# A change to a kernel

A Trainium2 kernel in Tile. Each change is traced through the code before it is run; then its result is given, and at the end why.

## The inputs

From the reference program:

~~~python
kernel_name = 'mk_decoder_preln_d1_seqx_r8_c8e0a4'
~~~

The reference program's inputs, by name, type and shape:

~~~text
x: float32 [32, 128, 128]
ctx_768: float32 [32, 128, 96]
L0_attn_Wh: float32 [128, 128]
L0_attn_bh: float32 [128]
L0_attn_Wq: float32 [128, 128]
L0_attn_bq: float32 [128]
L0_attn_Wk: float32 [128, 128]
L0_attn_bk: float32 [128]
L0_attn_Wv: float32 [128, 128]
L0_attn_bv: float32 [128]
L0_attn_beta: float32 [128]
L0_attn_ln_w: float32 [128]
L0_attn_ln_b: float32 [128]
L0_attn_Wo: float32 [128, 128]
L0_attn_bo: float32 [128]
L0_xattn_Wq: float32 [128, 1024]
L0_xattn_Wk: float32 [96, 1024]
L0_xattn_Wv: float32 [96, 1024]
L0_xattn_Wo: float32 [1024, 128]
L0_xattn_bo: float32 [128]
L0_ffn_gate_w: float32 [128, 8]
L0_ffn_sh_gate: float32 [128, 256]
L0_ffn_sh_up: float32 [128, 256]
L0_ffn_sh_down: float32 [256, 128]
L0_ffn_rt_gate: float32 [8, 128, 256]
L0_ffn_rt_up: float32 [8, 128, 256]
L0_ffn_rt_down: float32 [8, 256, 128]
~~~

## The kernel

This version passes the check below. Parts that the changes do not touch are left out, as marked.

~~~python
from contextlib import ExitStack
import concourse.bass as bass
import concourse.tile as tile
from concourse import mybir
from concourse.masks import make_identity, make_upper_triangular
from concourse._compat import with_exitstack
F32 = mybir.dt.float32
I32 = mybir.dt.int32
U32 = mybir.dt.uint32
AF = mybir.ActivationFunctionType
ALU = mybir.AluOpType
AX = mybir.AxisListType
P = 128
EPS = 1e-5
class InTurn:
    def __init__(self, tc, engine):
        self.tc, self.engine, self.on, self.last = tc, engine, False, None
    def __getattr__(self, name):
        def issue(*operands, **more):
            make = getattr(self.engine, name)
            if not self.on:
                return make(*operands, **more)
            if self.last is None:
                self.last = make(*operands, **more)
            else:
                with self.tc.issue_after(self.last.ins):
                    self.last = make(*operands, **more)
            return self.last
        return issue
@with_exitstack
def kernel_body(
    ctx: ExitStack,
    tc: tile.TileContext,
    x: bass.AP,
    enc: bass.AP,
    a_wh: bass.AP,
    a_bh: bass.AP,
    a_wq: bass.AP,
    a_bq: bass.AP,
    a_wk: bass.AP,
    a_bk: bass.AP,
    a_wv: bass.AP,
    a_bv: bass.AP,
    a_beta: bass.AP,
    a_lnw: bass.AP,
    a_lnb: bass.AP,
    a_wo: bass.AP,
    a_bo: bass.AP,
    c_wq: bass.AP,
    c_wk: bass.AP,
    c_wv: bass.AP,
    c_wo: bass.AP,
    c_bo: bass.AP,
    gate_w: bass.AP,
    sh_gate: bass.AP,
    sh_up: bass.AP,
    sh_down: bass.AP,
    rt_gate: bass.AP,
    rt_up: bass.AP,
    rt_down: bass.AP,
    out: bass.AP,
):
    nc = tc.nc
    B, S, D = x.shape
    DE = enc.shape[2]
    INNER = c_wq.shape[1]
    NE, _, FF = rt_gate.shape
    HA = 16
    DA = D // HA
    HX = 16
    DH = INNER // HX
    NJ = INNER // P
    GT = 4
    NG = B // GT
    GW = GT * S
    NC = FF // P
    CAP = B * S
    NT = B * S // P + NE - 1
    WROW = 2 * FF
    XROW = D + 4
    QSCALE = 1.0 / float(DH) ** 0.5
    const = ctx.enter_context(tc.tile_pool(name="const", bufs=1))
    small = ctx.enter_context(tc.tile_pool(name="small", bufs=4))
    ps_big = ctx.enter_context(
        tc.tile_pool(name="ps_big", bufs=1, space=bass.MemoryType.PSUM)
    )
    dram = ctx.enter_context(
        tc.tile_pool(name="dram", bufs=1, space=bass.MemoryType.DRAM)
    )
    ps_mm = ctx.enter_context(
        tc.tile_pool(name="ps_mm", bufs=6, space=bass.MemoryType.PSUM)
    )
    def big(name):
        return ps_big.tile([P, 2, 512], F32, tag="big", name=name)
    def bank(name):
        return ps_mm.tile([P, 512], F32, tag="mm", name=name)
    xg = []
    def load_x(g):
        t = const.tile([P, GT, D], F32, tag=f"x{g}", name=f"x{g}")
        nc.sync.dma_start(
            out=t, in_=x[g * GT : (g + 1) * GT].rearrange("b s d -> s b d")
        )
        xg.append(t)
    load_x(0)
    load_x(1)
    ident = const.tile([P, P], F32, tag="ident", name="ident")
# ... lines 107 to 112 stand in the diff
    make_upper_triangular(nc, before, 1.0, diag=False)
    zero8 = const.tile([P, NE], F32, tag="zero8", name="zero8")
    nc.gpsimd.memset(zero8, 0.0)
    region = const.tile([P, NE], F32, tag="region", name="region")
    for e in range(NE):
        nc.gpsimd.memset(region[:, e : e + 1], float(e * CAP))
    fill = const.tile([P, CAP // P], F32, tag="fill", name="fill")
    nc.gpsimd.iota(
        fill,
        [[P, CAP // P]],
        base=0,
        channel_multiplier=0,
        allow_small_or_imprecise_dtypes=True,
    )
    tileno = const.tile([P, NT], F32, tag="tileno", name="tileno")
    nc.gpsimd.iota(
        tileno,
        [[1, NT]],
        base=0,
        channel_multiplier=0,
        allow_small_or_imprecise_dtypes=True,
    )
    rank = const.tile([P, NE], F32, tag="rank", name="rank")
    for e in range(NE):
        nc.gpsimd.memset(rank[:, e : e + 1], float(NE - e))
    hsel = const.tile([P, HA], F32, tag="hsel", name="hsel")
    hmask = const.tile([P, D + HA], F32, tag="hmask", name="hmask")
    second_part = ctx.enter_context(ExitStack())
    pb = second_part.enter_context(tc.tile_pool(name="pb", bufs=3))
    pe = second_part.enter_context(tc.tile_pool(name="pe", bufs=2))
    pq = second_part.enter_context(tc.tile_pool(name="pq", bufs=8))
    first_part = ctx.enter_context(ExitStack())
    wa = first_part.enter_context(tc.tile_pool(name="wa", bufs=1))
    wq_a = wa.tile([P, D], F32, tag="wq_a", name="wq_a")
    wkv_a = wa.tile([P, 2 * D], F32, tag="wkv_a", name="wkv_a")
    bkv_r = wa.tile([P, 2 * D], F32, tag="bkv_r", name="bkv_r")
# ... lines 149 to 153 left out
    def column(src, name, queue):
        t = wa.tile([P, 1], F32, tag=name, name=name)
        queue.dma_start(out=t, in_=src.rearrange("(p o) -> p o", o=1))
# ... lines 157 to 159 left out
    def load_e(g):
        if g < NG:
# ... lines 162 to 167 left out
    wk_x = const.tile([DE, INNER], F32, tag="wk_x", name="wk_x")
# ... lines 169 to 180 left out
    def late_constants():
        nc.vector.tensor_reduce(
            hsel, ident.rearrange("p (i h) -> p h i", h=HA), AX.X, ALU.add
        )
        nc.vector.tensor_copy(
            hmask.rearrange("p (i h) -> p i h", h=HA),
            hsel.unsqueeze(1).to_broadcast([P, DA + 1, HA]),
        )
        nc.vector.tensor_tensor(hb_c, bh_c, beta_c, ALU.add)
    wq_x = const.tile([P, INNER], F32, tag="wq_x", name="wq_x")
    nc.sync.dma_start(out=wq_x, in_=c_wq)
    wv_x = const.tile([DE, INNER], F32, tag="wv_x", name="wv_x")
    nc.sync.dma_start(out=wv_x, in_=c_wv)
    wo_x = const.tile([P, NJ, D], F32, tag="wo_x", name="wo_x")
    nc.sync.dma_start(out=wo_x, in_=c_wo.rearrange("(j p) d -> p j d", p=P))
    bo_x = const.tile([P, D], F32, tag="bo_x", name="bo_x")
    nc.sync.dma_start(out=bo_x, in_=c_bo.partition_broadcast(P))
    load_e(1)
    for g in range(2, NG):
        load_x(g)
    gw_f = const.tile([P, NE], F32, tag="gw_f", name="gw_f")
    nc.sync.dma_start(out=gw_f, in_=gate_w)
    wg_f = const.tile([P, FF], F32, tag="wg_f", name="wg_f")
    wu_f = const.tile([P, FF], F32, tag="wu_f", name="wu_f")
    wd_f = const.tile([P, NC, D], F32, tag="wd_f", name="wd_f")
    wall = dram.tile([NE * P, WROW], F32, tag="wall", name="wall")
    NROW = NE * CAP + 8 * P
    xsort = dram.tile([NROW, XROW], F32, tag="xsort", name="xsort")
    ytok = dram.tile([B * S + 8 * P, D], F32, tag="ytok", name="ytok")
    pa = first_part.enter_context(tc.tile_pool(name="pa", bufs=2))
    def load_ffn():
        nc.sync.dma_start(out=wg_f, in_=sh_gate)
        nc.sync.dma_start(out=wu_f, in_=sh_up)
        nc.sync.dma_start(out=wd_f, in_=sh_down.rearrange("(c p) h -> p c h", p=P))
        nc.sync.dma_start(out=wall[:, 0:FF], in_=rt_gate.rearrange("e h i -> (e h) i"))
        nc.sync.dma_start(
            out=wall[:, FF : 2 * FF], in_=rt_up.rearrange("e h i -> (e h) i")
        )
    zeros = const.tile([P, 4, XROW], F32, tag="zeros", name="zeros")
    nc.gpsimd.memset(zeros, 0.0)
    nc.gpsimd.memset(zeros[:, :, D], 1.0e6)
    nobody = const.tile([P, 8], F32, tag="nobody", name="nobody")
    nc.gpsimd.iota(
        nobody,
        [[P, 8]],
        base=B * S,
# ... lines 227 to 229 left out
    tokno = const.tile([P, NG, GT], F32, tag="tokno", name="tokno")
    nc.gpsimd.iota(
        tokno,
        [[GT * S, NG], [S, GT]],
        base=0,
# ... lines 235 to 237 left out
    cleared_by = []
    def clear_sorted(g):
        n = GT * S
        first = [e * CAP + g * n for e in range(NE)]
        if g == NG - 1:
            first += range(NE * CAP, NROW, n)
        for r in first:
            ins = nc.sync.dma_start(
                out=xsort[r : r + n].rearrange("(p k) d -> p k d", p=P), in_=zeros
            )
            for put in sorted_by:
                tc.declare_no_dep(ins.ins, put.ins, reason="those rows lie in front")
            cleared_by.append(ins)
    def unordered(ins, done, why):
        for other in done:
            tc.declare_no_dep(ins.ins, other.ins, reason=why)
        done.append(ins)
    sorted_by, stored_by = [], []
    last = {}
    pe_, dve, act_, pool_ = (
        InTurn(tc, e) for e in (nc.tensor, nc.vector, nc.scalar, nc.gpsimd)
    )
    def statistics(src, name):
        stats = small.tile([P, GT, 6], F32, tag="stats", name=f"st_{name}")
        mv = small.tile([P, GT, 2], F32, tag="mv", name=f"mv_{name}")
# ... lines 263 to 265 left out
        var = small.tile([P, GT], F32, tag="var", name=f"var_{name}")
        dve.tensor_scalar(var, mv[:, :, 1], EPS, None, ALU.add)
        rstd = small.tile([P, GT], F32, tag="rstd", name=f"rstd_{name}")
        pool_.tensor_tensor(rstd, var, nhalf, ALU.pow)
        return mv, rstd
    def normalized(src, of, pool, name):
        mv, rstd = of
        xn = pool.tile([P, GT, D], F32, tag="xn", name=f"xn_{name}")
        for t in range(GT):
            dve.tensor_scalar(
# ... lines 276 to 279 left out
                ALU.subtract,
                ALU.mult,
            )
        return xn
    def transposed(src, n, rows, name):
        ps = bank(name)
        for t in range(n):
            pe_.transpose(ps[0:rows, t * P : (t + 1) * P], src[:, t, :], ident)
        return ps
    W = D + HA
    def attention(g):
        xr = xg[g]
        yield "S"
        of = statistics(xr, f"a{g}")
        yield "M"
        xn = normalized(xr, of, pa, f"a{g}")
        yield "P"
        ps = transposed(xn, GT, P, f"xnTp_a{g}")
        yield "E"
        xnT = pa.tile([P, GW], F32, tag="xnT", name=f"xnT_a{g}")
        act_.copy(xnT, ps)
        kv = pa.tile([P, GT, 2 * D + HA], F32, tag="kv", name=f"kv_a{g}")
        pool_.memset(kv[:, :, 2 * D : 2 * D + HA], 1.0)
        yield "P"
        kvps = []
        for a in range(2):
            kvp = bank(f"kvp{g}_{a}").rearrange("p (t c) -> p t c", t=2)
            for t in range(2):
                rows = slice((2 * a + t) * S, (2 * a + t + 1) * S)
# ... lines 309 to 313 left out
        pe_.matmul(qp, lhsT=wq_a, rhs=xnT, start=True, stop=True)
# ... lines 315 to 376 left out
        of = statistics(att, f"n{g}")
# ... lines 378 to 381 left out
        hp = bank(f"hp{g}")
        pe_.matmul(hp, lhsT=wh_a, rhs=xnT, start=True, stop=True)
        yield "E"
        lnT = pa.tile([P, GW], F32, tag="lnT", name=f"lnT{g}")
        act_.activation(lnT, lnp, AF.Identity, bias=lnb_c, scale=lnw_c)
        gT = pa.tile([P, GW], F32, tag="gT", name=f"gT{g}")
        dve.scalar_tensor_tensor(gT, hp, hb_c, lnT, ALU.add, ALU.mult)
        yield "P"
        op = bank(f"op{g}")
        op4 = op.rearrange("p (t c) -> p t c", t=GT)
        for t in range(GT):
            pe_.matmul(
                op4[:, t, :],
                lhsT=gT[:, t * S : (t + 1) * S],
# ... lines 396 to 399 left out
        yield "E"
        ob = pa.tile([P, GT, D], F32, tag="ob", name=f"ob{g}")
        dve.tensor_tensor(
            ob, op4, bo_a.unsqueeze(1).to_broadcast([P, GT, D]), ALU.add
        )
        dve.scalar_tensor_tensor(xr, ob, 0.0, xr, ALU.max, ALU.add)
    x3T = {}
    onehot = const.tile([P, NG, GT, NE], F32, tag="onehot", name="onehot")
    counted = {"n": region}
    steps = [(g, s, b) for g in range(NG) for s in range(2) for b in range(GT)]
    eT_of, xnT_of, qk_of = {}, {}, {}
    def encoder(g, evict):
        eT = pe.tile([DE, GW], F32, tag="eT", name=f"eT{g}")
# ... lines 413 to 415 left out
    def prologue(g):
        xr = xg[g]
        yield "S"
        of = statistics(xr, f"b{g}")
        yield "M"
        xn = normalized(xr, of, pe, f"b{g}")
        pool_.tensor_tensor(
            xr, xr, bo_x.unsqueeze(1).to_broadcast([P, GT, D]), ALU.add
        )
        yield "P"
# ... lines 426 to 428 left out
        yield "E"
        if g not in eT_of:
            eT_of[g] = pe.tile([DE, GW], F32, tag="eT", name=f"eT{g}")
            dve.tensor_copy(eT_of[g], ep[0:DE, :])
            load_e(g + 2)
        xnT_of[g] = pe.tile([P, GW], F32, tag="xnT", name=f"xnT_b{g}")
        act_.copy(xnT_of[g], xp)
    def keys(g, s, j, evict):
        cols = slice((4 * s + j) * P, (4 * s + j + 1) * P)
        t = pq.tile([P, 2, GW], F32, tag="qk", name=f"qk{g}_{s}_{j}")
        kp = bank(f"xkp{g}_{s}_{j}")
        pe_.matmul(kp, lhsT=wk_x[:, cols], rhs=eT_of[g], start=True, stop=True)
        evict(t[:, 1, :], kp)
        qk_of[g, s, j] = t
    def queries(g, s, j):
        cols = slice((4 * s + j) * P, (4 * s + j + 1) * P)
        qp = bank(f"xqp{g}_{s}_{j}")
        pe_.matmul(qp, lhsT=wq_x[:, cols], rhs=xnT_of[g], start=True, stop=True)
        act_.activation(qk_of[g, s, j][:, 0, :], qp, AF.Copy, scale=QSCALE)
    v_of, pr_of, sums_of, prT_of, oT_of = {}, {}, {}, {}, {}
    def values(k):
        g, s, b = steps[k]
        vp = bank(f"vp{k}")
        pe_.matmul(
            vp,
            lhsT=eT_of[g][:, b * S : (b + 1) * S],
            rhs=wv_x[:, s * 512 : (s + 1) * 512],
            start=True,
            stop=True,
        )
        v_of[k] = pb.tile([P, 512], F32, tag="v", name=f"v{k}")
        dve.tensor_copy(v_of[k], vp)
    def scores(k):
        g, s, b = steps[k]
        rows = slice(b * S, (b + 1) * S)
        sc = big(f"sc{k}")
        for j in range(4):
            for p in range(2):
                half = slice(p * DH, (p + 1) * DH)
                last["PE"] = pe_.matmul(
                    sc[:, p, j * P : (j + 1) * P],
                    lhsT=qk_of[g, s, j][half, 0, rows],
                    rhs=qk_of[g, s, j][half, 1, rows],
                    start=True,
                    stop=True,
                )
        nmax = small.tile([P, 8], F32, tag="nmax", name=f"nmax{k}")
        dve.tensor_reduce(
            nmax,
            sc.rearrange("p a (j k) -> p (a j) k", j=4),
            AX.X,
            ALU.max,
            negate=True,
        )
        pr = pb.tile([P, 2, 4, P], F32, tag="pr", name=f"pr{k}")
        sums = small.tile([P, 8], F32, tag="sums", name=f"sums{k}")
        for p in range(2):
            for j in range(4):
                last["ACT"] = act_.activation(
                    pr[:, p, j, :],
                    sc[:, p, j * P : (j + 1) * P],
                    AF.Exp,
                    bias=nmax[:, 4 * p + j : 4 * p + j + 1],
                    accum_out=sums[:, 4 * p + j : 4 * p + j + 1],
                )
        pr_of[k], sums_of[k] = pr, sums
    def divide(k):
        pr = pr_of[k].rearrange("p a j k -> p (a j) k")
        rs = small.tile([P, 8], F32, tag="rs", name=f"rs{k}")
        dve.reciprocal(rs, sums_of.pop(k))
        pool_.tensor_tensor(
            pr, pr, rs.unsqueeze(2).to_broadcast([P, 8, P]), ALU.mult
        )
    def turn(k):
        pr = pr_of.pop(k)
        prT = pb.tile([P, 2, 512], F32, tag="prT", name=f"prT{k}")
        dve.tensor_copy(prT[:, 0, :], transposed(pr[:, 0], 4, P, f"prTa{k}"))
        act_.copy(prT[:, 1, :], transposed(pr[:, 1], 4, P, f"prTb{k}"))
        prT_of[k] = prT
    def mix(k):
        av = bank(f"avp{k}")
        v, prT = v_of.pop(k), prT_of.pop(k)
        for j in range(4):
            for p in range(2):
                h = 2 * j + p
                pe_.matmul(
                    av[p * DH : (p + 1) * DH, j * P : (j + 1) * P],
                    lhsT=v[:, h * DH : (h + 1) * DH],
                    rhs=prT[:, p, j * P : (j + 1) * P],
                    start=True,
                    stop=True,
                )
        oT_of[k] = pb.tile([P, 4, S], F32, tag="oT", name=f"oT{k}")
        dve.tensor_copy(oT_of[k].rearrange("p j s -> p (j s)"), av)
    def project(k):
        g, s, b = steps[k]
        oT, xr = oT_of.pop(k), xg[g]
        yp = bank(f"xyp{k}")
        for j in range(4):
            pe_.matmul(
                yp[:, 0:D],
                lhsT=oT[:, j, :],
                rhs=wo_x[:, 4 * s + j, :],
                start=(j == 0),
                stop=(j == 3),
            )
        dve.tensor_tensor(xr[:, b, :], yp[:, 0:D], xr[:, b, :], ALU.add)
    def router(g):
        if g < NG - 1:
            yield "E"
            yield "E"
            yield "E"
        yield "S"
        of = statistics(xg[g], f"c{g}")
        yield "M"
        x3 = normalized(xg[g], of, pe, f"c{g}")
        yield "P"
        ps = transposed(x3, GT, P, f"x3Tp{g}")
        yield "E"
        xt = const.tile([P, GW], F32, tag=f"x3T{g}", name=f"x3T{g}")
        act_.copy(xt, ps)
        x3T[g] = xt
        yield "P"
        lp = bank(f"lp{g}")
        for t in range(GT):
            pe_.matmul(
                lp[:, t * NE : (t + 1) * NE],
                lhsT=xt[:, t * S : (t + 1) * S],
                rhs=gw_f,
                start=True,
                stop=True,
            )
        yield "E"
        lg = small.tile([P, GT, NE], F32, tag="lg", name=f"lg{g}")
        dve.tensor_copy(lg.rearrange("p t e -> p (t e)"), lp[:, 0 : GT * NE])
        top = small.tile([P, GT], F32, tag="top", name=f"top{g}")
        dve.tensor_reduce(top, lg, AX.X, ALU.max)
        eq = small.tile([P, GT, NE], F32, tag="eq", name=f"eq{g}")
        dve.tensor_tensor(
            eq, lg, top.unsqueeze(2).to_broadcast([P, GT, NE]), ALU.is_equal
        )
        rk = small.tile([P, GT, NE], F32, tag="rk", name=f"rk{g}")
        dve.tensor_tensor(
            rk, eq, rank.unsqueeze(1).to_broadcast([P, GT, NE]), ALU.mult
        )
        first = small.tile([P, GT], F32, tag="first", name=f"first{g}")
        dve.tensor_reduce(first, rk, AX.X, ALU.max)
        oh = onehot[:, g]
        dve.tensor_tensor(
# ... lines 578 to 614 stand in the diff
        score = small.tile([P, GT], F32, tag="score", name=f"score{g}")
        dve.reciprocal(score, en1)
        xs = pe.tile([P, GT, XROW], F32, tag="xs", name=f"xs{g}")
        pool_.memset(xs[:, :, D:XROW], 0.0)
        dve.tensor_copy(xs[:, :, D], tokno[:, g])
        dve.tensor_tensor(
# ... lines 621 to 626 stand in the diff
                out_offset=bass.IndirectOffsetOnAxis(ap=row[:, t : t + 1], axis=0),
                in_=xs[:, t, :],
# ... lines 629 to 634 stand in the diff
    def place(*which):
        for at in which:
            for one in list(beside):
                if one[0] == at:
                    one[0] = next(one[1], None)
                    if one[0] is None:
                        beside.remove(one)
                        if one[2] is not None:
                            begin(one[2]())
    begin(attention(0), lambda: prologue(0))
    place("S")
    late_constants()
    tick = 0
    while beside and 0 not in xnT_of:
        place("M", "P")
        if tick == 0:
            encoder(0, act_.copy)
            begin(attention(1), lambda: prologue(1))
        else:
            k = tick - 1
            keys(0, k // 4, k % 4, act_.copy)
        place("E", "S")
        tick += 1
    for k in range(tick - 1, 8):
        keys(0, k // 4, k % 4, act_.copy)
    for j in range(4):
# ... lines 661 to 941 stand in the diff
    "L0_attn_Wv", "L0_attn_bv", "L0_attn_beta", "L0_attn_ln_w", "L0_attn_ln_b",
    "L0_attn_Wo", "L0_attn_bo",
    "L0_xattn_Wq", "L0_xattn_Wk", "L0_xattn_Wv", "L0_xattn_Wo", "L0_xattn_bo",
    "L0_ffn_gate_w", "L0_ffn_sh_gate", "L0_ffn_sh_up", "L0_ffn_sh_down",
    "L0_ffn_rt_gate", "L0_ffn_rt_up", "L0_ffn_rt_down",
]
_OUTS = [((32, 128, 128), "float32")]
def kernel(**inputs):
    import numpy as _np
    import concourse.bacc as _bacc
    import concourse.tile as _tile
    from concourse import mybir as _mybir
    from concourse.bass_utils import run_bass_kernel_spmd as _run
    nc = _bacc.Bacc("TRN2", target_bir_lowering=False, num_devices=1)
    arrays, args = {}, []
    for name in _INS:
        a = _np.ascontiguousarray(inputs[name])
        arrays[f"in_{name}_dram"] = a
        args.append(nc.dram_tensor(f"in_{name}_dram", a.shape, _mybir.dt.from_np(a.dtype), kind="ExternalInput").ap())
    for i, (shape, dtype) in enumerate(_OUTS):
        dt = _mybir.dt.from_np(_np.dtype(dtype))
        args.append(nc.dram_tensor(f"out_{i}_dram", shape, dt, kind="ExternalOutput").ap())
    with _tile.TileContext(nc) as tc:
        kernel_body(tc, *args)
    r = _run(nc, [arrays], core_ids=[0])
    got = tuple(r.results[0][f"out_{i}_dram"] for i in range(len(_OUTS)))
    return got[0]
~~~

## The check

Each version is built for the chip and then run in the instruction-level simulator with its race detector on. The run must end, and the outputs must be finite and agree with the reference within bounds. A version can fail by a data race, a semaphore race, a deadlock, NaN or inf, wrong values, a read of memory that it has not written, or a refusal by the build. The simulator fills memory that was never written with NaN and refuses most reads of bytes that still belong to an earlier tile. Tile gives a tile its slot at its first write; tiles of one tag take their slots in the order in which the code first writes them, while other ready work may be reordered; a deadlock over slots is found when the kernel is built.

## Change 1, to the kernel above

~~~diff
--- before.py
+++ after.py
@@ -107,6 +107,8 @@
     make_identity(nc, ident)
     nhalf = const.tile([P, GT], F32, tag="nhalf", name="nhalf")
     nc.gpsimd.memset(nhalf, -0.5)
+    inv_e = const.tile([P, GT], F32, tag="inv_e", name="inv_e")
+    nc.gpsimd.memset(inv_e, 0.36787944117144233)
     onesP = const.tile([P, P], F32, tag="onesP", name="onesP")
     nc.gpsimd.memset(onesP, 1.0)
     before = const.tile([P, P], F32, tag="before", name="before")
@@ -578,37 +580,7 @@
             oh, rk, first.unsqueeze(2).to_broadcast([P, GT, NE]), ALU.is_equal
         )
         en = small.tile([P, GT], F32, tag="en", name=f"en{g}")
-        act_.activation(en, top, AF.Exp, scale=-1.0)
-        yield "P"
-        ohf = oh.rearrange("p t e -> p (t e)")
-        cp = bank(f"cp{g}")
-        pe_.matmul(cp[:, 0 : GT * NE], lhsT=before, rhs=ohf, start=True, stop=True)
-        pe_.matmul(
-            cp[:, GT * NE : 2 * GT * NE], lhsT=onesP, rhs=ohf, start=True, stop=True
-        )
-        yield "E"
-        base = small.tile([P, GT + 1, NE], F32, tag="base", name=f"base{g}")
-        dve.tensor_copy(base[:, 0, :], counted["n"])
-        for t in range(GT):
-            dve.tensor_tensor(
-                base[:, t + 1, :],
-                base[:, t, :],
-                cp[:, (GT + t) * NE : (GT + t + 1) * NE],
-                ALU.add,
-            )
-        counted["n"] = base[:, GT, :]
-        pos = small.tile([P, GT, NE], F32, tag="pos", name=f"pos{g}")
-        dve.tensor_tensor(
-            pos,
-            base[:, 0:GT, :],
-            cp[:, 0 : GT * NE].rearrange("p (t e) -> p t e", e=NE),
-            ALU.add,
-        )
-        dve.tensor_tensor(pos, pos, oh, ALU.mult)
-        rowno = small.tile([P, GT], F32, tag="rowno", name=f"rowno{g}")
-        dve.tensor_reduce(rowno, pos, AX.X, ALU.add)
-        row = small.tile([P, GT], U32, tag="row", name=f"row{g}")
-        dve.tensor_copy(row, rowno)
+        pool_.tensor_tensor(en, inv_e, top, ALU.pow)
         yield "M"
         en1 = small.tile([P, GT], F32, tag="en1", name=f"en1{g}")
         dve.tensor_scalar(en1, en, 1.0, None, ALU.add)
@@ -621,6 +593,36 @@
             xs[:, :, 0:D], x3, score.unsqueeze(2).to_broadcast([P, GT, D]), ALU.mult
         )
         yield "P"
+        ohf = oh.rearrange("p t e -> p (t e)")
+        cp = bank(f"cp{g}")
+        pe_.matmul(cp[:, 0 : GT * NE], lhsT=before, rhs=ohf, start=True, stop=True)
+        pe_.matmul(
+            cp[:, GT * NE : 2 * GT * NE], lhsT=onesP, rhs=ohf, start=True, stop=True
+        )
+        yield "E"
+        base = small.tile([P, GT + 1, NE], F32, tag="base", name=f"base{g}")
+        dve.tensor_copy(base[:, 0, :], counted["n"])
+        for t in range(GT):
+            dve.tensor_tensor(
+                base[:, t + 1, :],
+                base[:, t, :],
+                cp[:, (GT + t) * NE : (GT + t + 1) * NE],
+                ALU.add,
+            )
+        counted["n"] = base[:, GT, :]
+        pos = small.tile([P, GT, NE], F32, tag="pos", name=f"pos{g}")
+        dve.tensor_tensor(
+            pos,
+            base[:, 0:GT, :],
+            cp[:, 0 : GT * NE].rearrange("p (t e) -> p t e", e=NE),
+            ALU.add,
+        )
+        dve.tensor_tensor(pos, pos, oh, ALU.mult)
+        rowno = small.tile([P, GT], F32, tag="rowno", name=f"rowno{g}")
+        dve.tensor_reduce(rowno, pos, AX.X, ALU.add)
+        row = small.tile([P, GT], U32, tag="row", name=f"row{g}")
+        dve.tensor_copy(row, rowno)
+        yield "P"
         for t in range(GT):
             put = pool_.indirect_dma_start(
                 out=xsort,
@@ -629,6 +631,191 @@
                 in_offset=None,
             )
             unordered(put, sorted_by, "every token has a row of its own")
+    def plan():
+        n = small.tile([P, NE], F32, tag="n", name="n_all")
+        dve.tensor_tensor(n, counted["n"], region, ALU.subtract)
+        more = const.tile([P, NE, CAP // P], F32, tag="more", name="more")
+        dve.tensor_tensor(
+            more,
+            n.unsqueeze(2).to_broadcast([P, NE, CAP // P]),
+            fill.unsqueeze(1).to_broadcast([P, NE, CAP // P]),
+            ALU.is_gt,
+        )
+        need = small.tile([P, NE], F32, tag="need", name="need")
+        dve.tensor_reduce(need, more, AX.X, ALU.add)
+        cum = small.tile([P, NE], F32, tag="cum", name="cum")
+        dve.tensor_tensor_scan(cum, need, zero8, 0.0, ALU.add, ALU.add)
+        past = const.tile([P, NT, NE - 1], F32, tag="past", name="past")
+        dve.tensor_tensor(
+            past,
+            cum[:, 0 : NE - 1].unsqueeze(1).to_broadcast([P, NT, NE - 1]),
+            tileno.unsqueeze(2).to_broadcast([P, NT, NE - 1]),
+            ALU.is_le,
+        )
+        which = small.tile([P, NT], F32, tag="which", name="which")
+        dve.tensor_reduce(which, past, AX.X, ALU.add)
+        dve.tensor_tensor(
+            past,
+            past,
+            need[:, 0 : NE - 1].unsqueeze(1).to_broadcast([P, NT, NE - 1]),
+            ALU.mult,
+        )
+        gone = small.tile([P, NT], F32, tag="gone", name="gone")
+        dve.tensor_reduce(gone, past, AX.X, ALU.add)
+        dve.tensor_tensor(gone, tileno, gone, ALU.subtract)
+        table = const.tile([P, NT, 2], I32, tag="table", name="table")
+        dve.tensor_scalar(table[:, :, 1], which, float(P), None, ALU.mult)
+        experts = const.tile([P, NT], I32, tag="experts", name="experts")
+        dve.tensor_scalar(which, which, float(CAP // P), None, ALU.mult)
+        dve.tensor_tensor(gone, gone, which, ALU.add)
+        dve.tensor_scalar(table[:, :, 0], gone, float(P), None, ALU.mult)
+        dve.tensor_copy(experts, table[:, :, 1])
+        return table, experts
+    act_of = {}
+    def hidden(g, c):
+        cols = slice(c * P, (c + 1) * P)
+        gate, up = bank(f"gate{g}_{c}"), bank(f"up{g}_{c}")
+        pe_.matmul(gate, lhsT=wg_f[:, cols], rhs=x3T[g], start=True, stop=True)
+        pe_.matmul(up, lhsT=wu_f[:, cols], rhs=x3T[g], start=True, stop=True)
+        yield
+        if c == 0:
+            act_of[g] = pools["g"].tile([P, NC, GW], F32, tag="act", name=f"act{g}")
+        sl = pools["g"].tile([P, GW], F32, tag="sl", name=f"sl{g}_{c}")
+        act_.activation(sl, gate, AF.Silu)
+        dve.tensor_tensor(act_of[g][:, c, :], sl, up, ALU.mult)
+    def down(g):
+        y = bank(f"yp{g}").rearrange("p (t c) -> p t c", t=GT)
+        for t in range(GT):
+            for c in range(NC):
+                pe_.matmul(
+                    y[:, t, :],
+                    lhsT=act_of[g][:, c, t * S : (t + 1) * S],
+                    rhs=wd_f[:, c, :],
+                    start=(c == 0),
+                    stop=(c == NC - 1),
+                )
+        yield
+        dve.tensor_tensor(xg[g], y, xg[g], ALU.add)
+    def shared(groups):
+        pieces = []
+        for g in groups:
+            first, *others = [hidden(g, c) for c in range(NC)]
+            pieces.append(first)
+            if g != groups[0]:
+                pieces.append(down(g - 1))
+            pieces += others
+        return pieces + [down(groups[-1])]
+    pieces, begun = [], []
+    def products():
+        begun.append(pieces.pop(0))
+        next(begun[-1])
+    def finish():
+        next(begun.pop(0), None)
+    def numbers(ap, engine):
+        _, got = nc.values_load_multi_w_load_instructions(
+            ap,
+            [engine],
+            min_val=0,
+            max_val=NROW - P,
+            skip_runtime_bounds_check_because="the plan keeps within the regions",
+        )
+        return got
+    def expert_of(w):
+        return nc.s_assert_within(
+            w,
+            0,
+            (NE - 1) * P,
+            skip_runtime_bounds_check_because="the plan counts experts",
+        )
+    def fetch(i):
+        n = min(TOGETHER, NT - i)
+        at = numbers(table[0:1, i : i + n, :], mybir.EngineType.SP)
+        wts, xts = [], []
+        for k in range(n):
+            wt = pools["w"].tile([P, WROW], F32, tag="wt", name=f"wt{i + k}")
+            w = expert_of(at[2 * k + 1])
+            nc.sync.dma_start(out=wt, in_=wall[bass.ds(w, P), :])
+            wts.append(wt)
+        for k in range(n):
+            xt = pools["w"].tile([P, XROW], F32, tag="xt", name=f"xt{i + k}")
+            get = nc.sync.dma_start(out=xt, in_=xsort[bass.ds(at[2 * k], P), :])
+            for put in cleared_by + sorted_by:
+                tc.add_manual_dep(
+                    get.ins,
+                    put.ins.name,
+                    mybir.DependencyInfo(
+                        mybir.DependencyClass.Sync, mybir.DependencyReason.DATA
+                    ),
+                    reason="the tile's tokens",
+                )
+            xts.append(xt)
+        fetched.extend(zip(wts, xts))
+    def routed(i, wt, xt):
+        tp = bank(f"tp{i}")
+        pe_.transpose(tp[:, 0:P], xt[:, 0:D], ident)
+        xT = pools["c"].tile([P, P], F32, tag="xT", name=f"xT{i}")
+        act_.copy(xT, tp[:, 0:P])
+        yield
+        yield
+        gu = bank(f"rgu{i}").rearrange("p (k t) -> p k t", t=P)
+        for k in range(2 * NC):
+            pe_.matmul(
+                gu[:, k, :],
+                lhsT=wt[:, k * P : (k + 1) * P],
+                rhs=xT,
+                start=True,
+                stop=True,
+            )
+        sl = pools["c"].tile([P, NC, P], F32, tag="rsl", name=f"rsl{i}")
+        act_.activation(sl, gu[:, 0:NC, :], AF.Silu)
+        act = pools["c"].tile([P, NC, P], F32, tag="ract", name=f"ract{i}")
+        dve.tensor_tensor(act, sl, gu[:, NC : 2 * NC, :], ALU.mult)
+        yield
+        yield
+        yp = bank(f"ryp{i}")
+        for c in range(NC):
+            pe_.matmul(
+                yp[:, 0:D],
+                lhsT=act[:, c, :],
+                rhs=pools["down"][:, c].rearrange("p e d -> p (e d)")[:, bass.ds(down_of[i], D)],
+                start=(c == 0),
+                stop=(c == NC - 1),
+            )
+        yt = pools["c"].tile([P, D], F32, tag="yt", name=f"yt{i}", bufs=8)
+        dve.tensor_copy(yt, yp[:, 0:D])
+        at = rows[:, i : i + 1]
+        dve.tensor_tensor(
+            at, xt[:, D : D + 1], nobody[:, i % 8 : i % 8 + 1], ALU.min
+        )
+        put = pool_.indirect_dma_start(
+            out=ytok,
+            out_offset=bass.IndirectOffsetOnAxis(ap=at, axis=0),
+            in_=yt,
+            in_offset=None,
+        )
+        unordered(put, stored_by, "every token is in one tile")
+    def gather(g, queue):
+        yg = pools["w"].tile([P, WROW], F32, tag="wt", name=f"yg{g}")[:, 0 : GT * D]
+        yg = yg.rearrange("p (t d) -> p t d", t=GT)
+        get = queue.dma_start(
+            out=yg,
+            in_=ytok[g * GW : (g + 1) * GW].rearrange("(b s) d -> s b d", s=S),
+        )
+        for put in stored_by:
+            tc.add_manual_dep(
+                get.ins,
+                put.ins.name,
+                mybir.DependencyInfo(
+                    mybir.DependencyClass.Sync, mybir.DependencyReason.DATA
+                ),
+                reason="the group's tokens",
+            )
+        return yg
+    def store(g, queue):
+        queue.dma_start(
+            out=out[g * GT : (g + 1) * GT].rearrange("b s d -> s b d"), in_=xg[g]
+        )
+    pools = {}
     beside = []
     def begin(work, then=None):
         beside.append([next(work), work, then])
@@ -661,281 +848,142 @@
         queries(0, 0, j)
     for engine in (pe_, dve, act_, pool_):
         engine.on = True
-    for i in range(len(steps) + 3):
+    for i in range(len(steps)):
         place("E")
-        if 1 <= i <= len(steps):
+        if i >= 1:
             divide(i - 1)
         if i + GT < len(steps):
             if steps[i + GT] not in qk_of:
                 keys(*steps[i + GT], dve.tensor_copy)
             queries(*steps[i + GT])
         place("S")
-        if 0 <= i - 2 < len(steps):
+        if i >= 2:
             mix(i - 2)
-        if i < len(steps):
-            scores(i)
-        if 0 <= i - 3:
+        scores(i)
+        if i >= 3:
             project(i - 3)
             if i % 8 == 2:
                 begin(router(steps[i - 3][0]))
         place("M")
-        if 0 <= i - 1 < len(steps):
+        if i >= 1:
             turn(i - 1)
-        if i < len(steps):
-            values(i)
+        values(i)
         place("P")
         if i % 8 == 3:
-            if i < len(steps):
-                clear_sorted(i // 8)
+            clear_sorted(i // 8)
             g = i // 8 + 2
             if g < NG:
                 begin(attention(g), lambda g=g: prologue(g))
         if i == 12:
             load_ffn()
-    while beside:
-        place("E", "S", "M", "P")
-    for engine in (pe_, dve, act_, pool_):
-        engine.on = False
-    first_part.close()
-    pd = ctx.enter_context(tc.tile_pool(name="pd", bufs=1, side="right"))
-    wdr = pd.tile([P, NC, NE, D], F32, tag="wdr", name="wdr")
-    for c in range(NC):
-        nc.sync.dma_start(
-            out=wdr[:, c],
-            in_=rt_down[:, c * P : (c + 1) * P, :].rearrange("e p d -> p e d"),
-        )
-    pg = ctx.enter_context(tc.tile_pool(name="pg", bufs=2, side="right"))
-    pc = ctx.enter_context(tc.tile_pool(name="pc", bufs=4, side="right"))
+        if i == len(steps) - 4:
+            first_part.close()
+            pools["g"] = ctx.enter_context(tc.tile_pool(name="pg", bufs=2, side="right"))
+            pools["c"] = ctx.enter_context(tc.tile_pool(name="pc", bufs=4, side="right"))
+            pd = ctx.enter_context(tc.tile_pool(name="pd", bufs=1, side="right"))
+            pools["down"] = pd.tile([P, NC, NE, D], F32, tag="wdr", name="wdr")
+            for c in range(NC):
+                nc.sync.dma_start(
+                    out=pools["down"][:, c],
+                    in_=rt_down[:, c * P : (c + 1) * P, :].rearrange("e p d -> p e d"),
+                )
+    HEAD = NG - 3
+    pieces += shared(range(HEAD))
+    n = len(steps)
+    place("E")
+    divide(n - 1)
+    place("S")
+    project(n - 3)
+    products()
+    mix(n - 2)
+    place("M")
+    finish()
+    turn(n - 1)
+    place("P")
+    products()
+    place("E")
+    finish()
+    mix(n - 1)
+    project(n - 2)
+    project(n - 1)
+    begin(router(NG - 1))
+    products()
+    products()
+    place("S")
+    finish()
+    place("M")
+    finish()
+    place("P")
+    products()
+    place("E")
+    place("P")
+    finish()
+    products()
+    place("E", "M")
+    place("P")
+    finish()
+    products()
+    place("E", "P")
+    assert not beside
+    table, experts = plan()
     second_part.close()
-    pw = ctx.enter_context(tc.tile_pool(name="pw", bufs=20, reuse_waits="tile"))
-    def plan():
-        n = small.tile([P, NE], F32, tag="n", name="n_all")
-        nc.vector.tensor_tensor(n, counted["n"], region, ALU.subtract)
-        more = const.tile([P, NE, CAP // P], F32, tag="more", name="more")
-        nc.vector.tensor_tensor(
-            more,
-            n.unsqueeze(2).to_broadcast([P, NE, CAP // P]),
-            fill.unsqueeze(1).to_broadcast([P, NE, CAP // P]),
-            ALU.is_gt,
-        )
-        need = small.tile([P, NE], F32, tag="need", name="need")
-        nc.vector.tensor_reduce(need, more, AX.X, ALU.add)
-        cum = small.tile([P, NE], F32, tag="cum", name="cum")
-        nc.vector.tensor_tensor_scan(cum, need, zero8, 0.0, ALU.add, ALU.add)
-        past = const.tile([P, NT, NE - 1], F32, tag="past", name="past")
-        nc.vector.tensor_tensor(
-            past,
-            cum[:, 0 : NE - 1].unsqueeze(1).to_broadcast([P, NT, NE - 1]),
-            tileno.unsqueeze(2).to_broadcast([P, NT, NE - 1]),
-            ALU.is_le,
-        )
-        which = small.tile([P, NT], F32, tag="which", name="which")
-        nc.vector.tensor_reduce(which, past, AX.X, ALU.add)
-        nc.vector.tensor_tensor(
-            past,
-            past,
-            need[:, 0 : NE - 1].unsqueeze(1).to_broadcast([P, NT, NE - 1]),
-            ALU.mult,
-        )
-        gone = small.tile([P, NT], F32, tag="gone", name="gone")
-        nc.vector.tensor_reduce(gone, past, AX.X, ALU.add)
-        nc.vector.tensor_tensor(gone, tileno, gone, ALU.subtract)
-        table = const.tile([P, NT, 2], I32, tag="table", name="table")
-        nc.vector.tensor_scalar(table[:, :, 1], which, float(P), None, ALU.mult)
-        experts = const.tile([P, NT], I32, tag="experts", name="experts")
-        nc.vector.tensor_scalar(which, which, float(CAP // P), None, ALU.mult)
-        nc.vector.tensor_tensor(gone, gone, which, ALU.add)
-        nc.vector.tensor_scalar(table[:, :, 0], gone, float(P), None, ALU.mult)
-        nc.vector.tensor_copy(experts, table[:, :, 1])
-        return table, experts
-    def shared(g):
-        act = pg.tile([P, NC, GW], F32, tag="act", name=f"act{g}")
-        for c in range(NC):
-            cols = slice(c * P, (c + 1) * P)
-            gate, up = bank(f"gate{g}_{c}"), bank(f"up{g}_{c}")
-            nc.tensor.matmul(
-                gate, lhsT=wg_f[:, cols], rhs=x3T[g], start=True, stop=True
-            )
-            nc.tensor.matmul(up, lhsT=wu_f[:, cols], rhs=x3T[g], start=True, stop=True)
-            sl = pg.tile([P, GW], F32, tag="sl", name=f"sl{g}_{c}")
-            nc.scalar.activation(sl, gate, AF.Silu)
-            last["act"] = nc.vector.tensor_tensor(
-                act[:, c, :], sl, up, ALU.mult
-            )
-        yield
-        xr = xg[g]
-        y = bank(f"yp{g}").rearrange("p (t c) -> p t c", t=GT)
-        for t in range(GT):
-            for c in range(NC):
-                last["tile"] = nc.tensor.matmul(
-                    y[:, t, :],
-                    lhsT=act[:, c, t * S : (t + 1) * S],
-                    rhs=wd_f[:, c, :],
-                    start=(c == 0),
-                    stop=(c == NC - 1),
-                )
-        yield
-        nc.vector.tensor_tensor(xr, y, xr, ALU.add)
-    def numbers(ap, engine):
-        _, got = nc.values_load_multi_w_load_instructions(
-            ap,
-            [engine],
-            min_val=0,
-            max_val=NROW - P,
-            skip_runtime_bounds_check_because="the plan keeps within the regions",
-        )
-        return got
-    def expert_of(w):
-        return nc.s_assert_within(
-            w,
-            0,
-            (NE - 1) * P,
-            skip_runtime_bounds_check_because="the plan counts experts",
-        )
-    def fetch(i):
-        n = min(TOGETHER, NT - i)
-        at = numbers(table[0:1, i : i + n, :], mybir.EngineType.SP)
-        wts, xts = [], []
-        for k in range(n):
-            wt = pw.tile([P, WROW], F32, tag="wt", name=f"wt{i + k}")
-            w = expert_of(at[2 * k + 1])
-            nc.sync.dma_start(out=wt, in_=wall[bass.ds(w, P), :])
-            wts.append(wt)
-        for k in range(n):
-            xt = pw.tile([P, XROW], F32, tag="xt", name=f"xt{i + k}")
-            get = nc.sync.dma_start(out=xt, in_=xsort[bass.ds(at[2 * k], P), :])
-            for put in cleared_by + sorted_by:
-                tc.add_manual_dep(
-                    get.ins,
-                    put.ins.name,
-                    mybir.DependencyInfo(
-                        mybir.DependencyClass.Sync, mybir.DependencyReason.DATA
-                    ),
-                    reason="the tile's tokens",
-                )
-            xts.append(xt)
-        fetched.extend(zip(wts, xts))
-    def in_turn(product, *operands, **more):
-        with tc.issue_after(last["tile"].ins):
-            last["tile"] = product(*operands, **more)
-    def routed(i, wt, xt):
-        tp = bank(f"tp{i}")
-        in_turn(nc.tensor.transpose, tp[:, 0:P], xt[:, 0:D], ident)
-        xT = pc.tile([P, P], F32, tag="xT", name=f"xT{i}")
-        nc.scalar.copy(xT, tp[:, 0:P])
-        yield
-        yield
-        gu = bank(f"rgu{i}").rearrange("p (k t) -> p k t", t=P)
-        for k in range(2 * NC):
-            in_turn(
-                nc.tensor.matmul,
-                gu[:, k, :],
-                lhsT=wt[:, k * P : (k + 1) * P],
-                rhs=xT,
-                start=True,
-                stop=True,
-            )
-        sl = pc.tile([P, NC, P], F32, tag="rsl", name=f"rsl{i}")
-        nc.scalar.activation(sl, gu[:, 0:NC, :], AF.Silu)
-        act = pc.tile([P, NC, P], F32, tag="ract", name=f"ract{i}")
-        nc.vector.tensor_tensor(act, sl, gu[:, NC : 2 * NC, :], ALU.mult)
-        yield
-        yield
-        if i % EXPERTS == 0:
-            down_of.extend(
-                expert_of(w)
-                for w in numbers(experts[0:1, i : i + EXPERTS], mybir.EngineType.PE)
-            )
-        yp = bank(f"ryp{i}")
-        for c in range(NC):
-            in_turn(
-                nc.tensor.matmul,
-                yp[:, 0:D],
-                lhsT=act[:, c, :],
-                rhs=wdr[:, c].rearrange("p e d -> p (e d)")[:, bass.ds(down_of[i], D)],
-                start=(c == 0),
-                stop=(c == NC - 1),
-            )
-        yt = pc.tile([P, D], F32, tag="yt", name=f"yt{i}", bufs=8)
-        nc.vector.tensor_copy(yt, yp[:, 0:D])
-        at = rows[:, i : i + 1]
-        nc.vector.tensor_tensor(
-            at, xt[:, D : D + 1], nobody[:, i % 8 : i % 8 + 1], ALU.min
-        )
-        put = nc.gpsimd.indirect_dma_start(
-            out=ytok,
-            out_offset=bass.IndirectOffsetOnAxis(ap=at, axis=0),
-            in_=yt,
-            in_offset=None,
-        )
-        unordered(put, stored_by, "every token is in one tile")
-    def gather(g):
-        yg = pw.tile([P, WROW], F32, tag="wt", name=f"yg{g}")[:, 0 : GT * D]
-        yg = yg.rearrange("p (t d) -> p t d", t=GT)
-        get = nc.sync.dma_start(
-            out=yg,
-            in_=ytok[g * GW : (g + 1) * GW].rearrange("(b s) d -> s b d", s=S),
-        )
-        for put in stored_by:
-            tc.add_manual_dep(
-                get.ins,
-                put.ins.name,
-                mybir.DependencyInfo(
-                    mybir.DependencyClass.Sync, mybir.DependencyReason.DATA
-                ),
-                reason="the group's tokens",
-            )
-        return yg
-    def store(g):
-        nc.sync.dma_start(
-            out=out[g * GT : (g + 1) * GT].rearrange("b s d -> s b d"), in_=xg[g]
-        )
-    def run(jobs, every=1):
-        going, waiting, tick = [], list(jobs), 0
-        while going or waiting:
-            if waiting and tick % every == 0:
-                going.append(waiting.pop(0)())
-            for r in list(going):
-                if next(r, r) is r:
-                    going.remove(r)
-            tick += 1
-    table, experts = plan()
+    pools["w"] = ctx.enter_context(tc.tile_pool(name="pw", bufs=20, reuse_waits="tile"))
     rows = const.tile([P, NT], U32, tag="rows", name="rows")
     TOGETHER = 3
-    EXPERTS = 13
     AHEAD = 18
-    HEAD = NG - 3
-    fetched, down_of = [], []
+    fetched = []
     while len(fetched) < AHEAD:
         fetch(len(fetched))
-    def routed_next(i):
-        if i % TOGETHER == 0 and len(fetched) < NT:
-            fetch(len(fetched))
-        return routed(i, *fetched[i])
-    with tc.issue_after(last["PE"].ins), tc.issue_after(last["ACT"].ins):
-        run([lambda g=g: shared(g) for g in range(HEAD)])
-    run([lambda i=i: routed_next(i) for i in range(NT)])
-    tail = list(range(HEAD, NG))
-    got = {g: gather(g) for g in range(NG)}
-    ending = [shared(g) for g in tail]
-    with tc.issue_after(last["tile"].ins):
-        next(ending[0])
-        next(ending[1])
-        next(ending[0])
-        next(ending[2])
-        next(ending[1])
-        next(ending[2])
-    for g in range(HEAD):
-        nc.gpsimd.tensor_tensor(xg[g], xg[g], got[g], ALU.add)
-        store(g)
-    done = tc.issue_after(last["act"].ins)
-    done.__enter__()
-    for g in tail:
-        nc.vector.tensor_tensor(xg[g], xg[g], got[g], ALU.add)
-    for g, part in zip(tail, ending):
-        next(part, None)
-        store(g)
-    done.__exit__(None, None, None)
+    while pieces:
+        products()
+        finish()
+    finish()
+    EXPERTS = 13
+    down_of = []
+    going = []
+    for i in range(NT + 5):
+        if i < NT:
+            if i % TOGETHER == 0 and len(fetched) < NT:
+                fetch(len(fetched))
+            going.append(routed(i, *fetched[i]))
+        if i % EXPERTS == 0 and i < NT:
+            with tc.issue_after(pe_.last.ins):
+                some = numbers(experts[0:1, i : i + EXPERTS], mybir.EngineType.PE)
+            down_of.extend(expert_of(w) for w in some)
+        for one in list(going):
+            if next(one, one) is one:
+                going.remove(one)
+    assert not going
+    pieces += shared(range(HEAD, NG))
+    products()
+    products()
+    finish()
+    got = {g: gather(g, nc.sync) for g in range(4)}
+    products()
+    finish()
+    got |= {g: gather(g, act_) for g in (4, 5)}
+    products()
+    finish()
+    got |= {g: gather(g, act_) for g in (6, 7)}
+    def added(g, engine):
+        engine.tensor_tensor(xg[g], xg[g], got[g], ALU.add)
+    for g in range(4):
+        added(g, pool_)
+        store(g, nc.sync)
+    while len(pieces) > 1:
+        products()
+        finish()
+    products()
+    added(4, dve)
+    store(4, nc.sync)
+    added(5, dve)
+    store(5, act_)
+    added(7, dve)
+    finish()
+    added(6, dve)
+    store(6, nc.sync)
+    finish()
+    store(7, act_)
 _INS = [
     "x", "ctx_768",
     "L0_attn_Wh", "L0_attn_bh", "L0_attn_Wq", "L0_attn_bq", "L0_attn_Wk", "L0_attn_bk",
~~~

### Trace

**1. Hunks in order.**
- Constants: new `inv_e` [128,4] in `const`, written by `nc.gpsimd.memset`.
- Router, first part: ACT `Exp` becomes `pool_.tensor_tensor(en, inv_e, top, ALU.pow)`, and the `cp`/`base`/`pos`/`row` block is removed here.
- Router, second part: that block returns after `xs`, with new yields.
- `plan`, `hidden`, `down`, `shared`, `products`, `finish`, `fetch`, `routed`, `gather` and `store` are defined earlier, and the compute in `plan`, `hidden`, `down` and `routed` uses the in-turn engines. Tags touched include `act`, `sl`, `mm`, `wt`, `xt`, `yt`.
- Main loop: 64 trips without the three extra. At i=60 the first part closes and the right-side pools open.
- Tail: drained by hand, with the shared expert's pieces in between; then the routed tiles, the gathers and the stores.

**2. Pow on GpSimd.** Does it compute the same number? `inv_e` is 1/e, so inv_e^top = exp(-top), with base first and exponent second, as in `pool_.tensor_tensor(rstd, var, nhalf, ALU.pow)`. `inv_e` and `top` are both [128,4] F32 in SBUF, so no PSUM operand reaches GpSimd. The memset fills `inv_e` before any router runs.

**3. Router order.** New yields: S, M, P, E, P, E, M, P, E, P, with three E first when g<7. `xs` needs `x3`, `score` and `tokno`, all written before it. `row` is written in the last E section and read by the scatter in the section after the final P. `cp` is read only after its matmuls.

Router 6 begins at i=58. E at 59 and 60; E, S, M, P at 61; E, P at 62; E, M, P at 63, which issues `cp`. The first tail `place("E")` writes `row`, and `place("P")` issues the scatter. Router 7 then begins, so `counted["n"]` advances 6 then 7. Its places run S, M, P, E, P, E+M, P, E+P, ten advances for ten yields. `assert not beside` is met as far as routers are concerned. The attention yields are partly left out, but their start (i=43 for group 7) is unchanged, and queries for group 7 at i=52 already need its prologue.

**4. Space.** With D=128 and GT=4, `yg` takes columns 0:512 of a `WROW`-wide tile, so 2·FF≥512. The `rgu` bank holds 2·NC·128 floats and must fit 512. Hence FF=256 and NC=2. The right pools are the old `pg`, `pc` and `pd` with the same tiles, opened while the same `pb`, `pe` and `pq` stand. Only the 16-byte `inv_e` is added. Growth is small, so no sum is needed.

**5. PSUM slots.** Six `mm` slots. In the tail the most pieces open together are h(1,0) and d(0): gate, up and y, three banks. Router banks are read soon afterwards. Readers of the older banks are traced before their slots are needed again, and the chains follow trace order, so no cycle shows up here.

**6. PE registers.** `down_of` for 13..25 is loaded at i=13 while tiles 9..12 still need theirs, since `routed` consumes an entry four trips after its start. That makes up to 17 live values instead of 13. The Trainium skill does not say how many registers an engine has, so the printed lines give no failure. Every `down_of[i]` exists when used, because the load at i=0, 13, 26 precedes trips 4, 17, 30.

**7. Shared pieces: is each `act` chunk written before `down` reads it?** `hidden` up to its `yield` only issues the two matmuls. The SiLU and `dve.tensor_tensor(act_of[g][:, c, :], sl, up, ALU.mult)` come in its second half, which `finish()` runs. `down(g)` reads `act_of[g][:, c, ...]` for c=0 and 1 in its first half, which `products()` runs. So both hidden pieces of g must be finished before `products()` takes `down(g)`.

The list for groups 0..4: 1 h00, 2 h01, 3 h10, 4 d0, 5 h11, 6 h20, 7 d1, 8 h21, 9 h30, 10 d2, 11 h31, 12 h40, 13 d3, 14 h41, 15 d4.

First trips: h00 is finished, then h01 is finished, and only then are 3 and 4 issued; d0 finds both chunks. Then h10, d0 and h11 finish; 6 is issued and finished; 7 (d1) is issued with h10 and h11 done. That is sound.

**8. The loop that empties the list.** On entry `begun` is [7].
~~~python
while pieces:
    products()
    finish()
finish()
~~~
Each trip issues piece k and then finishes k-1. When k is issued, everything up to k-2 is finished.
- Middle trip, k=10 (d2): finished through 8, h21 included. Good.
- k=13 (d3): finished through 11, h31 included. Good.
- Last trip, k=15 (d4): finished through 13. Piece 14, h41, is issued but not finished.

So the matmuls with `lhsT=act_of[4][:, 1, ...]` are traced before the multiply that writes `act_of[4][:, 1, :]`.

**9. Can dependency tracking or a slot rule repair the order?** Tile orders accesses by the trace: a read traced before a write makes the write wait for the read. It cannot turn this read into one that follows the write. `act_of[4]` exists, since h40 wrote chunk 0, so the tile has its slot and the read is no missing name. Tag `act` has two slots: act0, act2 and act4 share one. Chunk 1 of that slot, 2048 bytes per partition, was last written as act2's chunk 1. Those bytes still belong to an earlier tile, and the simulator refuses such a read.

**10. The ending list.** h50, h51, h60, d5, h61, h70, d6, h71, d7. Two issues and one finish, then one each. d5 is issued after h51 is finished, d6 after h61. `while len(pieces) > 1` ends with h71 open; the next `products()` issues d7, reading `act_of[7][:, 1, :]`, and h71 is finished only after `added(7, dve)`. The same fault occurs a second time, later.

**11. Gathers and stores, briefly.** Each gather carries a manual dependency on all of `stored_by`. Each `store(g)` is traced after both additions to `xg[g]`: groups 0..4 receive `down` earlier, 5 and 6 inside the pieces, 7 after the last `finish()`. These close.

**12. Weighing.** The certain fault is d4 reading act4's second chunk ahead of its write, in every schedule, because the trace itself has the order reversed. It comes before the routed tiles and before the d7 repeat. Wrong values would follow only if the stale read were let through. The register count is a lesser, unsupported risk. The forecast is a refused read of bytes that still hold another tile's data.

Verdict before the run: it reads memory that it has not written, or goes out of bounds (chance of passing: 4 in 100).

### Result

The version read memory that it had not written, or went out of bounds.

~~~text
RuntimeError: Attempt to read data for sbuf tensor act4_6460 (id: 998) accessed memory that's potentially conflicting with
  - act2_6196 (line 682, id: 942)
~~~

## Trying a fix

Step 8 found it: the message's act4_6460 is `act_of[4]`, whose chunk 1 `down(4)` reads before its multiply; act2_6196 is the slot's earlier tile. Step 10's repeat is `down(7)`. Each last `down` needs the open `hidden` finished before its `products()`.

~~~diff
--- before.py
+++ after.py
@@ -935,7 +935,9 @@
     while len(fetched) < AHEAD:
         fetch(len(fetched))
-    while pieces:
+    while len(pieces) > 1:
         products()
         finish()
+    finish()
+    products()
     finish()
     EXPERTS = 13
@@ -974,4 +976,5 @@
         products()
         finish()
+    finish()
     products()
     added(4, dve)
@@ -980,5 +983,4 @@
     store(5, act_)
     added(7, dve)
-    finish()
     added(6, dve)
     store(6, nc.sync)
~~~

Both last `down` pieces are now issued with an empty `begun`, so both chunks are written first. The number of `finish()` calls is unchanged, and the one left before `store(7, act_)` completes `down(7)`. No bank is held longer and no tile is added. The remaining risk is a fault that this one hid. None has support in the printed lines, so a pass is likelier. Chance of passing: 80 in 100.

The patched version passed the check.

The pass bears out the cause for the order before `down(4)`; no run reached the repeat at `down(7)`, nor tested its two hunks alone, and the patched version was not run on a chip. The patch cures the fault, since `down` reads both chunks. It gives up having the second hidden piece of groups 4 and 7 still open while `down` is issued. The printed lists show no further place to mend.

## Why change 1 failed

The check's own statement decides: the simulator refuses most reads of bytes that still belong to an earlier tile, and this matmul's read is one of them. Tile takes dependencies from the accesses in the order in which they are written, so it cannot put a later write in front of this read. In the first passing kernel, `shared(g)` wrote both chunks before its first `yield`. On a chip the order would give wrong values as well: the product would use group 2's chunk, or what then stood there (not run).

The trace in hindsight. The verdict was right, by the right cause: steps 8 and 9 decided it.

Step 5 is false: "the most pieces open together are h(1,0) and d(0)", "three banks". In the drain loop two hidden pieces overlap, h21 with h30 and h31 with h40, and at the ending h50 with h51, h51 with h60, and h61 with h70: four banks of six.

Step 10's second fault was not reached by the failing run; the patched version lacks it, since `finish()` completes h71 before d7 is issued. The register doubt of step 6 closes for the build and the simulator, because the patched version keeps that load and passes. Step 3 leaned partly on left-out attention yields and said so.

To carry over. When work is split into generator halves and run through a software pipeline, run the issue and finish calls by hand to the last trip: an interleaved piece that kept producer and consumer apart may be missing at the end of the list.
